# A change to a kernel

A Trainium2 kernel in raw Bass. Each change is traced through the code before it is run; then its result is given, and at the end why.

## The inputs

From the reference program:

~~~python
kernel_name = 'mk_adaln_d1_jaxref_r4_b2df3d'
~~~

The reference program's inputs, by name, type and shape:

~~~text
L0_attn_x: float32 [2, 2048, 256]
L0_attn_Wq: float32 [256, 256]
L0_attn_bq: float32 [256]
L0_attn_Aq: float32 [8, 256]
L0_attn_Bq: float32 [256, 8]
L0_attn_Wk: float32 [256, 256]
L0_attn_bk: float32 [256]
L0_attn_Ak: float32 [8, 256]
L0_attn_Bk: float32 [256, 8]
L0_attn_Wv: float32 [256, 256]
L0_attn_bv: float32 [256]
L0_attn_Av: float32 [8, 256]
L0_attn_Bv: float32 [256, 8]
L0_attn_Wo: float32 [256, 256]
L0_attn_bo: float32 [256]
L0_attn_Ao: float32 [8, 256]
L0_attn_Bo: float32 [256, 8]
L0_ffn_gate_w: float32 [8, 256]
L0_ffn_shared_gate: float32 [512, 256]
L0_ffn_shared_up: float32 [512, 256]
L0_ffn_shared_down: float32 [256, 512]
L0_ffn_r_gate: float32 [8, 512, 256]
L0_ffn_r_up: float32 [8, 512, 256]
L0_ffn_r_down: float32 [8, 256, 512]
L0_c: float32 [2, 256]
L0_wmod: float32 [256, 1536]
~~~

## The kernel

This version passes the check below. Parts that the changes do not touch are left out, as marked.

~~~python
from contextlib import ExitStack
import numpy as np
import concourse.bass as bass
from concourse import mybir
F32 = mybir.dt.float32
BF16 = mybir.dt.bfloat16
U32 = mybir.dt.uint32
ALU = mybir.AluOpType
ACT = mybir.ActivationFunctionType
AX = mybir.AxisListType
P = 128
B, S, D = 2, 2048, 256
H, DH = 16, 16
R = 8
LORA_SCALE = 2.0
F, E = 512, 8
T = B * S
HALF = D // P
FC = F // P
CH = 512
NCH = T // CH
CPB = S // CH
TPC = CH // P
NT = T // P
KT = S // P
NH = B * H
NTILE = NT + E - 1
NSLOT = NTILE * P
ZERO = 3
EPS = 1e-5
AHEAD = 2
HROWS = 4 * DH
LROWS = 2 * DH
HT = KT // 2
HS = S // 2
PAIRS = HT * CPB
LEAD = 12
UNITS = 2 * PAIRS
STACK = 16 * 8
LOWS = 16 * 6
MROWS = LOWS + 16 * 4
UQ = 2 * D // P
EARLY = 2 * CPB
SLOTS = 6
BESIDE = 8
TAGS = 4
XW = D + TAGS
RING = 3
TURN_AT = 2
NSC = 4
NX = 4
NB = 3
# ... lines 53 to 58 stand in the diff
class Region:
    def __init__(self, nc, start, end):
        self.nc, self.at, self.end = nc, start, end
    def __call__(self, name, shape, dt=F32):
        size = int(np.prod(shape[1:])) * (2 if dt == BF16 else 4)
        t = self.nc.alloc_sbuf_tensor_at(name, shape, dt, offset=self.at)
        self.at += -(-size // 32) * 32
        assert self.at <= self.end, name
        return t
class Steps:
    def __init__(self, eng, sem):
        self.eng, self.sem, self.count, self.loop = eng, sem, 0, None
    def __call__(self, ins):
        ins.then_inc(self.sem, 1)
        self.count += 1
        self.eng.wait_ge(self.sem, self.count if self.loop is None else self.loop + self.count)
    def turns(self, index, per):
        self.loop, self.first = index * per, self.count
    def close(self, trips, per):
        assert self.count == self.first + per, (self.count, self.first, per)
        self.count, self.loop = self.first + trips * per, None
class Ring:
    def __init__(self):
        self.place, self.released = {}, []
        count = {"dve": 0, "act": 0}
        for n in range(NH + 1):
            for m in range(PAIRS if n < NH else 0):
                for u in range(2):
                    self.add((n, m, u), "dve", count)
                if n and m == TURN_AT:
                    self.add((n - 1, "turned"), "act", count)
        self.add((NH - 1, "turned"), "act", count)
        self.total = count
    def add(self, what, engine, count):
        self.place[what] = len(self.released)
        count[engine] += 1
        self.released.append((engine, count[engine]))
    def bank(self, what):
        return 4 + self.place[what] % RING
    def made(self, what):
        return self.place[what] + 1
    def taken(self, what):
        return self.released[self.place[what]][1]
def buffers(name, shape, dt, region, n=2):
    return [region(f"{name}{i}", shape, dt) for i in range(n)]
def block_kernel(nc, io, out):
    with ExitStack() as ctx:
        def sem(name):
            return ctx.enter_context(nc.semaphore(name))
        ps = ctx.enter_context(nc.psum_tensor("ps", [P, 8, 512], F32))
# ... lines 109 to 111 left out
        o_dram = scratch("head_out", (NH, P, CH))
        rl_dram = scratch("inverse_sums", (NH * CPB, CH))
        n2_dram = scratch("n2_rows", (NCH, P, TPC, D))
        mod_dram = scratch("ffn_modulation", (B, 2, D))
        x1_dram = scratch("x1_rows", (NCH, P, TPC, D))
        xg_dram = scratch("biased_rows", (CPB, P, TPC, D))
        x2_dram = scratch("x2_rows", (T + P, D))
        xs_dram = scratch("sorted_in", (NSLOT, XW))
# ... lines 120 to 135 left out
        zero_row = held("zero_row", [P, XW])
        sums = held("sums", [P, CH])
        tags = held("tags", [P, NT + 1, TAGS])
        iotas = held("iotas", [P, E + NT + NTILE])
        stage_at = held.at
# ... lines 141 to 149 left out
        head_out = r("head_out_sb", [P, CH])
        prob_at = r.at
# ... lines 152 to 169 left out
        gtmp_at = r.at
        x_t = [v_all[:, KT + TPC * g:KT + TPC * (g + 1), :] for g in range(CPB)]
        x_t += [t[:] for t in buffers("x_t", [P, TPC, D], F32, r, CPB)]
        hT = buffers("hT", [P, HALF, CH], F32, r)
        qf = buffers("qf", [P, CH], F32, r, UQ)
        parts = buffers("parts", [P, 3, CH], BF16, r, SLOTS)
        stats = buffers("stats", [P, TPC, 6], F32, r)
        mv = r("mv", [P, NCH, TPC, 2])
        std = r("std", [P, NCH, TPC])
        r = Region(nc, r.at, queries_at)
# ... lines 180 to 183 left out
        rest = buffers("rest", [P, CH], F32, r, UQ)
        adapters_at = r.at
# ... lines 186 to 188 left out
        hT += [r(f"hT{n}", [P, HALF, CH]) for n in range(2, CPB)]
# ... lines 190 to 195 left out
        before = r("before", [P, P])
# ... lines 197 to 200 left out
        l_in = buffers("l_in", [P, HALF, CH], F32, r, CPB)
        o_in = buffers("o_in", [P, HALF, CH], F32, r, CPB)
        xg = buffers("xg", [P, TPC, D], F32, Region(nc, down_at, queries_at), CPB)
        o_first = buffers("o_first", [P, HALF, CH], F32, Region(nc, stage_at, stage_at + 4 * KT * D), CPB)
        r = Region(nc, stage_at, late_at)
        h2T = r("h2T", [P, HALF, T])
        after_h2T = r.at
        xg += [r(f"xg{g}", [P, TPC, D]) for g in range(CPB, NCH)]
        n2 = buffers("n2", [P, TPC, D], F32, r, NN2)
        after_n2 = r.at
        sgate = buffers("sgate", [P, CH], F32, r)
        hid = [r("hid0", [P, FC, CH])]
# ... lines 213 to 225 left out
        stats2 = buffers("stats2", [P, TPC, 6], F32, r)
        mv2 = r("mv2", [P, NCH, TPC, 2])
        std2 = r("std2", [P, NCH, TPC])
        shift2 = r("shift2", [P, NCH, TPC])
        xs = [r("xs0", [P, XW])]
        eout = buffers("eout", [P, D], F32, Region(nc, after_n2, after_n2 + 2 * 4 * CH), NX)
        r = Region(nc, after_h2T, after_n2)
        xr = buffers("xr", [P, TPC, D], F32, r)
        hid.append(r("hid1", [P, FC, CH]))
        ymod = r("ymod", [P, TPC, D])
        sc_x = buffers("sc_x", [P, XW], F32, r, NSC)
        xs += [r(f"xs{n}", [P, XW]) for n in range(1, NX)]
# ... lines 238 to 301 left out
        s_rl = sem("s_rl")
# ... lines 303 to 322 left out
        s_n2T = sem("s_n2T")
        s_h2T = sem("s_h2T")
# ... lines 325 to 329 left out
        s_route = sem("s_route")
        s_sig = sem("s_sig")
        s_scaled = sem("s_scaled")
        s_shifted = sem("s_shifted")
        s_scx = [sem(f"s_scx{u}") for u in range(NSC)]
        s_scat = [sem(f"s_scat{u}") for u in range(NSC)]
        s_xr = [sem(f"s_xr{u}") for u in range(2)]
# ... lines 337 to 341 left out
        s_x2st = [sem(f"s_x2st{u}") for u in range(2)]
# ... lines 343 to 366 left out
        rows = lambda dram, t, n: dram[bass.ds(t * P, n * P), :].rearrange("(t p) d -> p t d", p=P)
# ... lines 368 to 370 left out
        def moments(dve, step, g):
            dve.wait_ge(s_x[g], 16)
            for t in range(TPC):
# ... lines 374 to 376 left out
            for t in range(TPC):
                a = dve.bn_aggr(mv[:, g, t, :], stats[g % 2][:, t, :])
            a.then_inc(s_var, 1)
        def normalize(dve, step, g):
            dve.wait_ge(s_std, g + 1)
            step(dve.reciprocal(std[:, g, :], std[:, g, :]))
            for t in range(TPC):
# ... lines 384 to 386 left out
        def load_rows(eng, g):
            eng.dma_start(x_t[g], rows(io["x"], g * TPC, TPC)).then_inc(s_x[g], 16)
# ... lines 389 to 416 left out
        def adapt(pe, first):
            for m in range(first, first + 2):
# ... lines 419 to 422 left out
        def turn_chunk(pe, g):
            pe.wait_ge(s_norm, g + 1)
            wait(pe, s_hT, g)
            for k in range(HALF):
                for t in range(TPC):
# ... lines 428 to 442 left out
        def setup_vector(dve, step):
            def effective(first):
                dve.wait_ge(s_lora, first // 2 + 1)
                for m in range(first, first + 2):
# ... lines 447 to 487 left out
        def project_sync(sp):
            def store(g, *which):
                for o in which:
                    n, half = unit(g, o), o % 2
                    sp.wait_ge(s_qf_free, UQ + n + 1)
                    dst = qk_dram[o // 2].rearrange("s (b c) t -> c s b t", b=B)
                    b, j = g // CPB, g % CPB
                    sp.dma_start(dst[half * P:(half + 1) * P, :, b:b + 1, j * CH:(j + 1) * CH].squeeze(2),
                                 parts[n % SLOTS][:]).then_inc(s_parts[n % SLOTS], 16)
            for g in range(CPB):
                store(g, 0, 2)
            parts_stored(sp, EARLY)
            stack_high(sp, (0, 0), 0)
            store(0, 1)
            store(0, 3)
            stack_low(sp, (0, 0), 0)
            store(1, 1)
            stack_low(sp, (0, 0), 1)
            store(1, 3)
            stack_high(sp, (0, 1), 0)
            store(2, 1)
            stack_high(sp, (0, 1), 1)
            store(2, 3)
            stack_low(sp, (0, 1), 0)
            store(3, 1)
            stack_low(sp, (0, 1), 1)
            store(3, 3)
            for dst, src in late_loads:
                sp.dma_start(dst[:], src).then_inc(s_late, 16)
            for g in range(CPB, NCH - 1):
                store(g, *range(UQ))
            store(NCH - 1, 0, 1)
            maxima(sp, (0, 0))
            store(NCH - 1, 2, 3)
        def project_tensor(pe):
# ... lines 523 to 532 left out
            def modulation(c):
                wait(pe, s_mod, c - 1)
# ... lines 535 to 596 left out
        def project_scalar(act):
# ... lines 598 to 601 left out
            def modulate(g):
                act.wait_ge(s_xn_free, g + 1)
                wait(act, s_v, 1 + 2 * (g - CPB + 1))
# ... lines 605 to 609 left out
            def take(g, o):
                n = unit(g, o)
                slot, bank, scale = n % UQ, 2 + n % 2, 0.25 if o < 2 else 1.0
                act.wait_ge(s_unit, n + 1)
                act.wait_ge(s_qf_free, n + 1)
                act.activation(qf[slot][:], ps[:, bank, :], ACT.Identity, bias=bqk[:, o:o + 1], scale=scale)
                act.wait_ge(s_parts[n % SLOTS], 16 * (n // SLOTS + 1))
                act.activation(parts[n % SLOTS][:, 0, :], ps[:, bank, :], ACT.Identity, bias=bqk[:, o:o + 1],
                               scale=scale).then_inc(s_qbank_free, 1)
# ... lines 619 to 626 left out
            for g in range(CPB):
# ... lines 628 to 631 left out
                take(g, 0)
# ... lines 633 to 636 left out
                take(g, 2)
# ... lines 638 to 640 left out
            for g in range(CPB):
                if g == CPB - 1:
                    modulate(CPB)
                take(g, 1)
                if g:
                    middle(unit(g - 1, 3))
                take(g, 3)
# ... lines 648 to 651 left out
            for g in range(CPB, NCH - 1):
                modulate(g + 1)
                for o in range(UQ):
                    take(g, o)
                    middle(unit(g, o) - 1)
            for o in range(UQ):
                take(NCH - 1, o)
# ... lines 659 to 664 left out
        def project_vector(dve, step):
            dve.sem_inc(s_vbank_free, 1)
            def v(g, half):
                dve.wait_ge(s_v, 2 * g + half + 2)
                dve.tensor_tensor(v_all[:, TPC * g + 2 * half:TPC * g + 2 * half + 2, :],
# ... lines 670 to 693 left out
        def fill_ones(pool, step, p):
            for u in range(2):
                step(pool.memset(k_low[p][u * HROWS + LROWS:u * HROWS + LROWS + 2, :], 1.0))
        def project_gpsimd(pool, step):
            pool.sem_inc(s_qf_free, UQ)
            for p in range(NB):
                pool.sem_inc(s_mrows[p], 64)
                step(pool.memset(vs[p][:], 0.0))
                step(pool.memset(vs[p][:, :, DH:DH + 1], 1.0))
            fill_ones(pool, step, 0)
            pool.sem_inc(s_rows, 1)
            def remainder(n):
                pool.wait_ge(s_qbank_free, AHEAD + n + 1)
                pool.tensor_tensor(rest[n % UQ][:], qf[n % UQ][:], parts[n % SLOTS][:, 0, :],
                                   ALU.subtract).then_inc(s_rest, 1)
            def last_part(n):
                pool.wait_ge(s_mid, n + 1)
                pool.tensor_tensor(parts[n % SLOTS][:, 2, :], rest[n % UQ][:], parts[n % SLOTS][:, 1, :],
                                   ALU.subtract).then_inc(s_qf_free, 1)
            remainder(0)
            for n in range(1, EARLY):
                remainder(n)
                last_part(n - 1)
            last_part(EARLY - 1)
            for n in range(EARLY, UQ * NCH):
                remainder(n)
                if n > EARLY:
                    last_part(n - 1)
                if n == UQ * CPB + 3:
                    pool.wait_ge(s_vbank_free, 1 + 2 * CPB)
                    pool.wait_ge(s_qf_free, UQ + n)
                    fill_ones(pool, step, 1)
                    stage(pool, (0, 0))
                if n == UQ * NCH - 3:
                    split_maxima(pool, step, 0)
            last_part(UQ * NCH - 1)
        num = lambda h: NB * h[0] + h[1]
        nth = lambda h: h[0] + h[1] // NB
        buf = lambda h: h[1] % NB
        plus = lambda h, k: (h[0], h[1] + k)
        SUM_HEADS = ((0, H), (H, H + H // 2), (H + H // 2, NH))
        def sum_halves(part):
            first, last = (CPB * h for h in SUM_HEADS[part])
            n, w, at, col = last - first, CH // 2, (0, 0, P // 2)[part], (0, CH // 2, CH // 2)[part]
            return [(sums[at + h * n:at + (h + 1) * n, col:col + w], slice(first, last), slice(h * w, (h + 1) * w))
                    for h in range(2)]
        def fetch_sums(sp, part):
            sp.wait_ge(s_hstore, 16 * (SUM_HEADS[part][1] + 1))
            for dst, pairs, cols in sum_halves(part):
# ... lines 743 to 756 stand in the diff
            mine = slice(num(h) * DH, (num(h) + 1) * DH)
            for part in range(2):
                at = slice(u * HROWS + part * LROWS, u * HROWS + (part + 1) * LROWS)
                eng.dma_start(q_high[p][at, :], q_parts[0:2, mine, u * HS:(u + 1) * HS]).then_inc(done, 16)
                eng.dma_start(k_high[p][at, :], k_parts[part:part + 1].to_broadcast([2, B * D, S])[:, mine, :]
                              ).then_inc(done, 16)
        def stack_low(eng, h, u):
            p, q_parts, k_parts = buf(h), qk_dram[0], qk_dram[1]
            mine, first = slice(num(h) * DH, (num(h) + 1) * DH), u * HROWS
            eng.dma_start(q_low[p][first:first + LROWS, :], q_parts[0:3:2, mine, u * HS:(u + 1) * HS]
                          ).then_inc(s_mrows[p], 16)
            for n, part in enumerate((2, 0)):
                at = slice(first + n * DH, first + (n + 1) * DH)
                eng.dma_start(k_low[p][at, :], k_parts[part, mine, :]).then_inc(s_mrows[p], 16)
        def stack(eng, h):
            for u in range(2):
                stack_high(eng, h, u)
            for u in range(2):
                stack_low(eng, h, u)
        def maxima(sp, h):
            p = buf(h)
            sp.wait_ge(s_mb, num(h) + 1)
            for u in range(2):
                for m in range(2):
                    row = u * HROWS + LROWS + m
                    sp.dma_start(q_low[p][row:row + 1, :].rearrange("a (t c) -> a t c", t=HT),
                                 mb[p][u * HT:(u + 1) * HT, m, :]).then_inc(s_mrows[p], 16)
        def attend_sync(sp):
            parts_stored(sp, UQ * NCH)
            def head_store(h):
                sp.wait_ge(s_head, num(h) + 1)
                sp.dma_start(o_dram[bass.ds(num(h), 1)].squeeze(0), head_out[:]).then_inc(s_hstore, 16)
            def turn(h, last):
                if last >= 2:
                    sp.wait_ge(s_score, 2 * KT * num(h))
                    stack(sp, plus(h, 2))
                head_store(plus(h, -1))
                if last >= 1:
                    maxima(sp, plus(h, 1))
                prepare(num(h))
            def prepare(n):
                if n == X_AT - 1:
                    sp.wait_ge(s_gates, 1)
                    sp.dma_start(mod_dram.unsqueeze(0), rowmod[0:1, :, 1:3, :]).then_inc(s_modst, 16)
                if n == X_AT:
                    sp.wait_ge(s_modst, 16)
                    for b in range(B):
                        for v, k in ((0, 0), (0, 1), (1, 0), (1, 1)):
                            sp.dma_start(colffn[:, b, v, k:k + 1], mod_dram[b, v, k * P:(k + 1) * P].unsqueeze(1)
                                         ).then_inc(s_colffn, 16)
                    for c in range(CPB):
                        sp.dma_start(xg[c][:], rows(io["x"], (CPB + c) * TPC, TPC)).then_inc(s_xin, 16)
# ... lines 809 to 812 left out
                if n == XB_AT + 1:
                    sp.wait_ge(s_xgst, 16 * CPB)
                    for c in range(CPB):
                        sp.dma_start(xg[c][:], rows(io["x"], c * TPC, TPC)).then_inc(s_xin, 16)
                if n == FIRST_AT:
                    fetch_sums(sp, 0)
                if n == FIRST_AT + 1:
# ... lines 820 to 823 left out
                if n == FIRST_AT + 2:
                    store_inverse(sp, 0)
                if n == FIRST_AT + 3:
# ... lines 827 to 830 left out
                if n == NEXT_AT:
                    fetch_sums(sp, 1)
                if n == NEXT_AT + 2:
# ... lines 834 to 836 left out
                if n == NEXT_AT + 3:
# ... lines 838 to 852 left out
        def wait_for_places(pe, *items):
            before = [ring.released[ring.place[what] - RING] for what in items if ring.place[what] >= RING]
            for engine, semaphore in (("dve", s_ring), ("act", s_turned)):
                wait(pe, semaphore, max([n for e, n in before if e == engine], default=0))
        def max_pair(pe, h, m):
# ... lines 858 to 863 left out
            for u in range(2):
                mine = slice(u * HROWS, (u + 1) * HROWS)
                pe.matmul(ps[:, ring.bank((n, m, u)), :], q_high[p][mine, t * P:(t + 1) * P],
                          k_high[p][mine, c * CH:(c + 1) * CH], start=True, stop=True).then_inc(s_max, 1)
# ... lines 868 to 872 left out
        def attend_tensor(pe):
# ... lines 874 to 876 left out
            def scores(h, kt, i):
# ... lines 878 to 881 left out
                for n, (keys, queries) in enumerate(((k_high[p], q_high[p]), (k_low[p], q_low[p]))):
                    for u in range(2):
                        mine = slice(u * HROWS, u * HROWS + (LROWS + 2 if n else HROWS))
                        mm = pe.matmul(ps[:, 2 * i + u, :], keys[mine, kt * P:(kt + 1) * P],
                                       queries[mine, i * CH:(i + 1) * CH], start=(n == 0), stop=(n == 1))
                mm.then_inc(s_score, 1)
            def weigh(h, kt):
                if kt == 0:
                    pe.wait_ge(s_vs, num(h) + 1)
                    pe.wait_ge(s_head, num(h))
                pe.wait_ge(s_exp_free, AHEAD + 2 * KT * num(h) + 2 * kt + 2)
                for j in range(CPB):
                    mm = pe.matmul(ps[32 * j:32 * j + 32, 7, :], vs[buf(h)][:, kt, :],
                                   prob[:, kt % 2, j * CH:(j + 1) * CH], start=(kt == 0), stop=(kt == KT - 1))
                mm.then_inc(s_prob_free, 1)
            def turn(h, after):
                for kt in range(1, KT + 1 if after else KT):
                    this = (h, kt) if kt < KT else (plus(h, 1), 0)
                    following = (h, kt + 1) if kt + 1 < KT else (plus(h, 1), kt + 1 - KT)
                    first, who = LEAD + 2 * (kt - 1), plus(h, 1)
                    if first >= PAIRS:
                        first, who = first - PAIRS, plus(h, 2)
                    beside = after >= (1 if who == plus(h, 1) else 2)
                    scores(*this, 1)
                    if beside:
                        max_pair(pe, who, first)
                    if first == TURN_AT and num(who) <= NH:
                        turn_maxima(pe, plus(who, -1))
                    weigh(h, kt - 1)
                    if beside:
                        max_pair(pe, who, first + 1)
                    if after or kt + 1 < KT:
                        scores(*following, 0)
                if not after:
                    weigh(h, KT - 1)
            pe.wait_ge(s_rows, 1)
            for m in range(BESIDE, LEAD):
                max_pair(pe, (0, 1), m)
            pe.wait_ge(s_mod, 4)
            scores((0, 0), 0, 0)
            scores((0, 0), 0, 1)
            scores((0, 0), 1, 0)
            for n in range(NH):
                turn((0, n), min(NH - 1 - n, 2))
        def reduce_pair(dve, h, m):
            n, t, c = num(h), m // CPB, m % CPB
            for u in range(2):
                what = (n, m, u)
                at = u * HT + t
                dve.wait_ge(s_max, ring.made(what))
                dve.tensor_reduce(mx[n % 2][:, at, c:c + 1], ps[:, ring.bank(what), :], AX.X,
                                  ALU.max).then_inc(s_ring, 1)
        def negate(dve, n):
            dve.wait_ge(s_ring, ring.taken((n, PAIRS - 1, 1)))
            dve.tensor_reduce(mneg[:], mx[n % 2][:], AX.X, ALU.max, negate=True).then_inc(s_neg, 1)
        def attend_vector(dve, step):
            for n in range(1, NH):
                for m in range(BESIDE if n == 1 else 0, PAIRS):
# ... lines 940 to 949 stand in the diff
            act.wait_ge(s_max, ring.made(what))
            wait(act, s_mb, n)
            act.copy(turned_sb[:], ps[0:KT, ring.bank(what), 0:P]).then_inc(s_turned, 1)
        def attend_scalar(act):
            act.sem_inc(s_exp_free, AHEAD)
            act.sem_inc(s_hstore, 16)
            act.activation(std[:, 0, 0:1], eps[:, 0:1], ACT.Exp)
            act.wait_ge(s_qf_free, UQ + UQ * NCH)
            def exps(n, kt):
                act.wait_ge(s_prob_free, KT * n + kt + 1)
                for half in range(2):
                    act.wait_ge(s_score, 2 * KT * n + 2 * kt + half + 1)
                    act.activation(prob[:, kt % 2, :].rearrange("p (u c n) -> p u c n", u=2, c=2)[:, :, half, :],
                                   ps[:, 2 * half:2 * half + 2, :], ACT.Exp).then_inc(s_exp_free, 1)
            def head_copy(n):
                act.wait_ge(s_prob_free, AHEAD + KT * (n + 1))
                act.wait_ge(s_hstore, 16 * (n + 1))
                act.copy(head_out[:], ps[:, 7, :]).then_inc(s_head, 1)
            for n in range(NH):
                for kt in range(KT):
                    exps(n, kt)
                    if n and kt == 0:
                        head_copy(n - 1)
                    if n + 1 < NH and LEAD + 2 * (kt - 1) == PAIRS + TURN_AT:
                        take_turned(act, n + 1)
            head_copy(NH - 1)
        def stage(pool, h):
            n = num(h)
            pool.tensor_copy(vs[buf(h)][:, :, 0:DH],
                             v_all[:, bass.ds(n // H * KT, KT), bass.ds(n % H * DH, DH)]).then_inc(s_vs, 1)
        def split_maxima(pool, step, n):
            p = n % NB
            pool.wait_ge(s_turned, n + 1)
            pool.wait_ge(s_mrows[p], 64 + MROWS * (n // NB))
            step(pool.tensor_copy(mb[p][:, 0, :], turned_sb[:]))
            pool.tensor_tensor(mb[p][:, 1, :], turned_sb[:], mb[p][:, 0, :], ALU.subtract).then_inc(s_mb, 1)
        def attend_gpsimd(pool, step):
            pool.wait_ge(s_late, 16 * len(late_loads))
            pool.tensor_copy(zero_row[:, D:XW], tags[:, NT, :]).then_inc(s_ones, 1)
            pool.wait_ge(s_ones, 1)
            pool.wait_ge(s_vbank_free, 1 + 2 * NCH)
            padded = xs_dram.rearrange("(n p) d -> p n d", p=P)
            def zero(piece):
                pool.dma_start(padded[:, bass.ds(piece * ZERO, ZERO), :],
                               zero_row[:].unsqueeze(1).to_broadcast([P, ZERO, XW])).then_inc(s_zero, 16)
            def bias(turn, b):
                pool.wait_ge(s_xin, 16 * CPB * (turn + 1))
                for c in range(CPB):
                    hold(pool)
                    pool.tensor_tensor(xg[c][:], xg[c][:], gbo[:, bass.ds(b, 1), :].to_broadcast([P, TPC, D]),
                                       ALU.add).then_inc(s_xb, 1)
            def following(n):
# ... lines 1002 to 1004 left out
                if i < E and u == 0:
                    pool.dma_start(rgT[:, bass.ds(i, 1)], io["rgT"][:, bass.ds(i, 1)]).then_inc(s_expert, 16)
# ... lines 1007 to 1014 left out
            pool.dma_start(x2_dram[T:T + P, :], zero_row[:, 0:D]).then_inc(s_zero, 16)
# ... lines 1016 to 1025 left out
            for n in range(2, NH):
# ... lines 1027 to 1032 left out
                if n == FIRST_AT + 6:
# ... lines 1034 to 1037 left out
                if n == NEXT_AT + 6:
# ... lines 1039 to 1044 left out
        def load_heads(sp, dst, c, b, k, done):
            heads = o_dram[bass.ds(b * H + k * (H // HALF), H // HALF)]
            sp.dma_start(dst[:, k, :], heads[:, bass.ds(32 * c, 32), :][:, 0:DH, :]).then_inc(done, 16)
        def load_inverse(sp, c, b, k, done):
            inv = rl_dram.rearrange("(n j) t -> n j t", j=CPB)[bass.ds(b * H + k * (H // HALF), H // HALF)]
            sp.dma_start(l_in[c][:, k, :], inv[:, bass.ds(c, 1), :].to_broadcast([H // HALF, DH, CH])
                         ).then_inc(done, 16)
        def merge_sync(sp):
            def store_x1(g):
                sp.wait_ge(s_x1, g + 1)
                sp.dma_start(x1_dram[g], xg[g][:]).then_inc(s_x1st, 16)
            def store_n2(g):
                sp.wait_ge(s_n2, g + 1)
                sp.dma_start(n2_dram[g], n2[g % NN2][:]).then_inc(s_n2st[g % NN2], 16)
# ... lines 1059 to 1094 left out
        def gate_up(pe, g, fc):
            bank = GATE_BANK[fc % 2]
            pe.wait_ge(s_gu_free, FC * g + fc + 1)
            for w, at in ((wgT, bank), (wuT, bank + 1)):
                for k in range(HALF):
                    mm = pe.matmul(ps[:, at, :], w[:, k, fc * P:(fc + 1) * P],
                                   h2T[:, k, bass.ds(g * CH, CH)], start=(k == 0), stop=(k == 1))
# ... lines 1102 to 1110 left out
        def merge_tensor(pe):
# ... lines 1112 to 1116 left out
            def out_proj(g):
                o, w = (o_first[g], woT) if g < CPB else (o_in[g - CPB], woT1)
                pe.wait_ge(s_on, min(g + 1, CPB) if g < CPB else 2 * CPB)
                wait(pe, s_onlast, g - CPB + 1)
                wait(pe, s_x1, g - 1)
                for t in range(TPC):
# ... lines 1123 to 1126 left out
            def turn(g):
                pe.wait_ge(s_n2, g + 1)
                wait(pe, s_h2T, g)
                for k in range(HALF):
                    for t in range(TPC):
                        mm = pe.transpose(ps[:, 2 + k, t * P:(t + 1) * P], n2[g % NN2][:, t, k * P:(k + 1) * P],
                                          ident[:])
                mm.then_inc(s_n2T, 1)
            def route_logits(g):
                pe.wait_ge(s_h2T, g + 1)
                pe.wait_ge(s_lg, g + 1)
                for t in range(TPC):
                    for k in range(HALF):
                        at = g * CH + t * P
                        mm = pe.matmul(ps[:, 7, t * E:(t + 1) * E], h2T[:, k, at:at + P],
# ... lines 1142 to 1167 left out
        def merge_vector(dve, step):
# ... lines 1169 to 1176 left out
            def moments2(g):
                dve.wait_ge(s_x1, g + 1)
                for t in range(TPC):
                    st = dve.bn_stats(stats2[g % 2][:, t, :], xg[g][:, t, :])
                step(st)
                hold(dve)
                for t in range(TPC):
                    a = dve.bn_aggr(mv2[:, g, t, :], stats2[g % 2][:, t, :])
                a.then_inc(s_var2, 1)
            def factors(g):
                dve.wait_ge(s_std2, g + 1)
                step(dve.reciprocal(std2[:, g, :], std2[:, g, :]))
                dve.scalar_tensor_tensor(shift2[:, g, :], mv2[:, g, :, 0], -1.0, std2[:, g, :], ALU.mult,
                                         ALU.mult).then_inc(s_shift2, 1)
            dve.wait_ge(s_xb, NCH)
            dve.wait_ge(s_xg, 16 * CPB)
            residual(0)
            moments2(0)
            factors(0)
            invert(dve, 2)
            for g in range(1, NCH):
                residual(g)
                moments2(g)
                factors(g)
                if 2 <= g < NCH - 2:
                    divide(g - 2)
        def merge_scalar(act):
            act.sem_inc(s_lg, 1)
            def root2(g):
                act.wait_ge(s_var2, g + 1)
                act.activation(std2[:, g, :], mv2[:, g, :, 1], ACT.Sqrt, bias=eps[:, 0:1]).then_inc(s_std2, 1)
            def normalize2(g):
                act.wait_ge(s_shift2, g + 1)
                wait(act, s_n2st[g % NN2], 16 * (g // NN2))
                for t in range(TPC):
                    a = act.activation(n2[g % NN2][:, t, :], xg[g][:, t, :], ACT.Identity,
                                       bias=shift2[:, g, t:t + 1], scale=std2[:, g, t:t + 1])
                a.then_inc(s_n2, 1)
            def take(g):
                act.wait_ge(s_n2T, g + 1)
                b = g // CPB
                for k in range(HALF):
                    a = act.activation(h2T[:, k, g * CH:(g + 1) * CH], ps[:, 2 + k, :], ACT.Identity,
                                       bias=colffn[:, b, 0, k:k + 1], scale=colffn[:, b, 1, k:k + 1])
                a.then_inc(s_h2T, 1)
            def take_logits(g):
                act.wait_ge(s_lgp, g + 1)
                act.copy(logits[:, TPC * g:TPC * (g + 1), :].rearrange("p t e -> p (t e)"),
                         ps[:, 7, 0:TPC * E]).then_inc(s_lg, 1)
            act.activation(std[:, 0, 0:1], eps[:, 0:1], ACT.Sqrt)
            act.wait_ge(s_colffn, 16 * 4 * B)
# ... lines 1228 to 1238 stand in the diff
            for g in range(4, NCH):
                take(g - 2)
                root2(g)
                take_logits(g - 3)
                normalize2(g)
            shared_silu(act, 0, 0)
            take(6)
            take_logits(5)
            shared_silu(act, 0, 1)
            take(7)
            take_logits(6)
            shared_silu(act, 0, 2)
            take_logits(7)
            shared_silu(act, 0, FC - 1)
        def shared_hidden(dve, g, u, fc):
            dve.wait_ge(s_silu, FC * g + fc + 1)
            if fc == 0:
                wait(dve, s_y, g - 1)
            dve.tensor_tensor(hid[u][:, fc, :], sgate[fc % 2][:], ps[:, GATE_BANK[fc % 2] + 1, :],
                              ALU.mult).then_inc(s_gu_free, 1)
        def route_vector(dve, step):
            for fc in range(FC - 1):
                shared_hidden(dve, 0, 0, fc)
            by_tile = lambda a: a.unsqueeze(2).to_broadcast([P, NT, E])
            by_expert = lambda a: a.unsqueeze(1).to_broadcast([P, NT, E])
            less8, firsts, tiles = iotas[:, 0:E], iotas[:, E:E + NT], iotas[:, E + NT:E + NT + NTILE]
            dve.wait_ge(s_lg, NCH + 1)
            step(dve.tensor_reduce(rmax[:], logits[:], AX.X, ALU.max))
            step(dve.tensor_tensor(rt[:], logits[:], by_tile(rmax[:]), ALU.is_ge))
            step(dve.tensor_tensor(rt[:], rt[:], by_expert(less8), ALU.mult))
            step(dve.tensor_reduce(rix[:], rt[:], AX.X, ALU.min))
            dve.tensor_tensor(onehot[:], by_expert(less8), by_tile(rix[:]), ALU.is_equal).then_inc(s_oh, 1)
            shared_hidden(dve, 0, 0, FC - 1)
            merged(dve)
            dve.wait_ge(s_rank, 1)
            in_tile, totals = (ps[:, RANK_BANK, k * NT * E:(k + 1) * NT * E].rearrange("p (t e) -> p t e", e=E)
                               for k in range(2))
            a, b = ra, rb
            step(dve.tensor_copy(a[:], totals))
            for s in (1, 2, 4, 8, 16):
                dve.tensor_copy(b[:, 0:s, :], a[:, 0:s, :])
                step(dve.tensor_tensor(b[:, s:, :], a[:, s:, :], a[:, :NT - s, :], ALU.add))
                a, b = b, a
            step(dve.tensor_tensor(cmp8[:], a[:, NT - 1, :].unsqueeze(2).to_broadcast([P, E, NT]),
                                   firsts.unsqueeze(1).to_broadcast([P, E, NT]), ALU.is_gt))
            need, p, q, at = (segs[:, k, :] for k in range(4))
            step(dve.tensor_reduce(need, cmp8[:], AX.X, ALU.add))
            step(dve.tensor_copy(p, need))
            for s in (1, 2, 4):
                dve.tensor_copy(q[:, 0:s], p[:, 0:s])
                step(dve.tensor_tensor(q[:, s:], p[:, s:], p[:, :E - s], ALU.add))
                p, q = q, p
            step(dve.tensor_tensor(at, p, need, ALU.subtract))
            shared_hidden(dve, 1, 1, 0)
            step(dve.tensor_scalar(at, at, float(P), None, ALU.mult))
            step(dve.tensor_tensor(rt[:], a[:], totals, ALU.subtract))
            step(dve.tensor_tensor(rt[:], rt[:], in_tile, ALU.add))
            shared_hidden(dve, 1, 1, 1)
            step(dve.tensor_tensor(rt[:], rt[:], by_expert(at), ALU.add))
            step(dve.tensor_tensor(rt[:], rt[:], onehot[:], ALU.mult))
            step(dve.tensor_reduce(rix[:], rt[:], AX.X, ALU.add))
            dve.tensor_copy(slot[:], rix[:])
            step(dve.tensor_tensor(tcmp[:], tiles.unsqueeze(2).to_broadcast([P, NTILE, E]),
                                   p.unsqueeze(1).to_broadcast([P, NTILE, E]), ALU.is_ge))
            step(dve.tensor_reduce(tile_f[:], tcmp[:], AX.X, ALU.add))
            dve.tensor_scalar(tile_e[:], tile_f[:], float(E - 1), None, ALU.min).then_inc(s_route, 1)
        def route_scalar(act):
# ... lines 1306 to 1354 stand in the diff
            for t in range(NT + 2):
                if t < NT:
                    scale(t)
                if 1 <= t <= NT:
                    shift(t - 1)
                if t >= 2:
                    scatter(t - 2)
        def shared_tensor(pe):
            def down(g, u):
                pe.wait_ge(s_gu_free, AHEAD + FC * (g + 1))
                for t in range(TPC):
                    for fc in range(FC):
                        mm = pe.matmul(ps[:, DOWN_BANK[u] + t // 2, t % 2 * D:(t % 2 + 1) * D],
                                       hid[u][:, fc, t * P:(t + 1) * P],
                                       wdT[:, fc, :], start=(fc == 0), stop=(fc == FC - 1))
                mm.then_inc(s_y, 1)
            def gate_up_all(g):
                for fc in range(FC):
                    gate_up(pe, g, fc)
            with pe.Fori(0, NCH // 2 - 1) as i:
                for u in range(2):
                    gate_up_all(2 * i + u + 1)
                    down(2 * i + u, u)
            gate_up_all(NCH - 1)
            down(NCH - 2, 0)
            down(NCH - 1, 1)
        def shared_silu(act, g, fc):
            act.wait_ge(s_gu, FC * g + fc + 1)
            act.wait_ge(s_gu_free, FC * g + fc + 1)
            act.activation(sgate[fc % 2][:], ps[:, GATE_BANK[fc % 2], :], ACT.Silu).then_inc(s_silu, 1)
        def shared_scalar(act):
            route_scalar(act)
            with act.Fori(1, NCH) as g:
                for fc in range(FC):
                    shared_silu(act, g, fc)
        def shared_vector(dve, step):
            def hidden(g, u):
                for fc in range(FC):
                    shared_hidden(dve, g, u, fc)
            def residual(g, u, nth, b):
                dve.wait_ge(s_y, g + 1)
                step(dve.tensor_tensor(ymod[:], ps[:, DOWN_BANK[u]:DOWN_BANK[u] + 2, :].rearrange(
                                           "p c (t d) -> p (c t) d", d=D),
                                       rowmod[:, bass.ds(b, 1), 3, :].to_broadcast([P, TPC, D]), ALU.mult))
                dve.wait_ge(s_xr[u], 16 * (nth + 1))
                dve.tensor_tensor(xr[u][:], xr[u][:], ymod[:], ALU.add).then_inc(s_x2, 1)
                dve.wait_ge(s_x2, g + 2)
            dve.sem_inc(s_x2, 1)
            for fc in range(2, FC):
                shared_hidden(dve, 1, 1, fc)
            with dve.Fori(0, NCH // 2 - 1) as i:
# ... lines 1406 to 1418 left out
        def turns(eng, turn, lead, step=None):
# ... lines 1420 to 1422 left out
            with eng.Fori(0, trips - 1) as i:
# ... lines 1424 to 1434 left out
        def routed_load(sp, k):
            u = tbuf(k)
            wait(sp, s_xs_free, tnum(k) - NX + 1)
            wait(sp, s_sel, tnum(k) - NX + 1)
            sp.dma_start(xs[u][:], xs_dram[bass.ds(tnum(k) * P, P), :]).then_inc(s_xs[u], 16)
        def routed_sync(sp):
            with sp.Fori(1, NTILE // NX) as i:
# ... lines 1442 to 1447 left out
        def routed_tensor(pe):
            pe.wait_ge(s_expert, 16 * E)
            pe.wait_ge(s_expert_late, 32 * E)
            def turn_in(k):
                pe.wait_ge(s_xsc, tnum(k) + 1)
                wait(pe, s_xsT, tnum(k))
# ... lines 1454 to 1463 left out
            def gate(k):
# ... lines 1465 to 1468 left out
                wait(pe, s_esig, tnum(k) - 1)
                gate_or_up(k, gate_w, egate_bank(k), s_egate)
            def up(k):
                pe.wait_ge(s_up_w, tnum(k) + 1)
                wait(pe, s_ehT, tnum(k) - 1)
                gate_or_up(k, up_w, eup_bank(k), s_eup)
            def down(k):
# ... lines 1476 to 1478 left out
                wait(pe, s_eout, tnum(k) - 1)
                for c in range(FC):
                    mm = pe.matmul(ps[:, 6 + u, 0:D], ehT[u][:, c, :], rdT[:, bass.ds(e, 1), c, :].squeeze(1),
                                   start=(c == 0), stop=(c == FC - 1))
                mm.then_inc(s_ey, 1)
            def expert_of(k):
                return pe.value_load(tile_e[0:1, bass.ds(tnum(k), 1)], min_val=0, max_val=E - 1)
# ... lines 1486 to 1495 left out
        def routed_scalar(act):
            def silu(k):
                u = pair(k)
                act.wait_ge(s_egate, tnum(k) + 1)
                wait(act, s_ehT, tnum(k) - 1)
                act.activation(esig[u][:].rearrange("p c n -> p (c n)"), ps[:, egate_bank(k), :],
                               ACT.Silu).then_inc(s_esig, 1)
            def weights(k):
                u = pair(k)
                e = act.value_load(tile_e[0:1, bass.ds(tnum(k), 1)], min_val=0, max_val=E - 1)
                wait(act, s_egate, tnum(k) - 1)
                act.copy(gate_w[u][:], rgT[:, bass.ds(e, 1)].squeeze(1)).then_inc(s_gate_w, 1)
                wait(act, s_eup, tnum(k) - 1)
                act.copy(up_w[u][:], ruT[:, bass.ds(e, 1)].squeeze(1)).then_inc(s_up_w, 1)
# ... lines 1510 to 1514 left out
            act.wait_ge(s_route, 1)
# ... lines 1516 to 1518 left out
        def routed_vector(dve, step, last_residual):
# ... lines 1520 to 1524 left out
            def rows_in(k):
                dve.wait_ge(s_xs_free, tnum(k) + 1)
                wait(dve, s_eup, tnum(k) - 1)
                dve.tensor_copy(xsT[pair(k)][:].rearrange("p c n -> p (c n)"), ps[:, 0, 0:D]).then_inc(s_xsT, 1)
            def hidden(k):
# ... lines 1530 to 1532 left out
                wait(dve, s_ey, tnum(k) - 1)
                dve.tensor_tensor(ehT[u][:].rearrange("p c n -> p (c n)"), esig[u][:].rearrange("p c n -> p (c n)"),
                                  ps[:, eup_bank(k), :], ALU.mult).then_inc(s_ehT, 1)
            def select(k):
                u, flag = pair(k), xs[tbuf(k)][:, D + 2:D + 4]
                wait(dve, s_eout, tnum(k) - 1)
# ... lines 1539 to 1541 left out
            def index(k):
                u = tbuf(k)
                wait(dve, s_ost[u], 16 * tnth(k))
                dve.tensor_copy(cix[u][:], xs[u][:, D + 1:D + 2]).then_inc(s_ix, 1)
            def take(k):
                dve.wait_ge(s_ey, tnum(k) + 1)
                dve.wait_ge(s_sel, tnum(k) + 1)
                dve.wait_ge(s_ix, tnum(k) + 1)
                dve.tensor_tensor(eout[tbuf(k)][:], ps[:, 6 + pair(k), 0:D], gsel[pair(k)][:],
                                  ALU.mult).then_inc(s_eout, 1)
# ... lines 1552 to 1556 left out
            def turn(k):
# ... lines 1558 to 1567 left out
                if this:
                    take(this)
# ... lines 1570 to 1573 left out
        def routed_gpsimd(pool):
            for u in range(2):
                pool.wait_ge(s_x2st[u], 16 * NCH // 2)
            def gather(k):
                u = tbuf(k)
                pool.wait_ge(s_ix, tnum(k) + 1)
                wait(pool, s_out, tnum(k) - NX + 1)
                hold(pool)
                pool.indirect_dma_start(x2_in[u][:], None, x2_dram, bass.IndirectOffsetOnAxis(cix[u][:, 0:1], 0)
                                        ).then_inc(s_x2in[u], 16)
            def scatter(k):
                u = tbuf(k)
                before_k = (k[0], k[1] - 1)
                wait(pool, s_ost[tbuf(before_k)], 16 * (tnth(before_k) + 1))
                pool.wait_ge(s_out, tnum(k) + 1)
                hold(pool)
                pool.indirect_dma_start(out, bass.IndirectOffsetOnAxis(cix[u][:, 0:1], 0), eout[u][:], None
# ... lines 1591 to 1639 left out
def laid_out(a):
# ... lines 1641 to 1645 left out
    at = lambda n: a["L0_attn_" + n]
    ffn = lambda n: a["L0_ffn_" + n]
    token = (np.arange(P)[:, None] + P * np.arange(NT + 1))[:, :, None]
    return {
        "x": at("x").reshape(T, D),
        "cT": a["L0_c"].T.reshape(HALF, P, B).transpose(1, 0, 2),
        "wmod": a["L0_wmod"].reshape(HALF, P, 6 * D).transpose(1, 0, 2),
        "loA": np.stack([at("A" + n) for n in names], 1),
        "loB": np.stack([at("B" + n).T for n in names], 1),
        "wT": np.stack([by_rows(at("W" + n)) for n in names], 1),
        "bqk": np.concatenate([at("bq").reshape(HALF, P), at("bk").reshape(HALF, P)]).T,
        "bv": at("bv"),
        "bo": at("bo"),
# ... lines 1659 to 1684 left out
~~~

## The check

Each version is built for the chip and then run in the instruction-level simulator with its race detector on. The run must end, and the outputs must be finite and agree with the reference within bounds. A version can fail by a data race, a semaphore race, a deadlock, NaN or inf, wrong values, a read of memory that it has not written, or a refusal by the build. The simulator fills memory that was never written with NaN and refuses most reads of bytes that still belong to an earlier tile. The race detector takes semaphore waits and drains, with what follows from them, as order. Queue order serves between TensorE's matmuls and transposes, except in the row-tile case below; on another engine it does not order a compute instruction's write after an earlier compute instruction's read, whatever the distance. It also counts as data races, when nothing orders them, two engines on one PSUM bank and 32-partition quadrant, reads included; two matmuls from different row tiles of one tiling mode into one bank and quadrant; and two Pool instructions in which different Q7 cores both read or both write the same 16 partitions, the cores being counted from each operand's start partition. A wait on an engine's compute instruction covers its earlier compute instructions. Most reads of SBUF or PSUM bytes last written under another tensor's name are refused, padding included.

## Change 1, to the kernel above

~~~diff
--- before.py
+++ after.py
@@ -53,6 +53,7 @@
 NN2 = 3
 X_AT, XB_AT = 2, 4
 FIRST_AT, NEXT_AT = 17, 24
+PIECES = 8
 def wait(eng, semaphore, n):
     if not isinstance(n, int) or n > 0:
         eng.wait_ge(semaphore, n)
@@ -743,14 +744,15 @@
                 sp.dma_start(dst, o_dram.rearrange("n (j r) t -> (n j) r t", r=32)[pairs, DH, cols]
                              ).then_inc(s_sums, 16)
         def store_inverse(sp, part):
-            sp.wait_ge(s_rl, part + 1)
+            sp.wait_ge(s_rl, PIECES * (part + 1))
             for src, pairs, cols in sum_halves(part):
                 sp.dma_start(rl_dram[pairs, cols], src).then_inc(s_rlst, 16)
-        def invert(dve, part):
+        def invert(dve, part, first=0, last=PIECES):
             at, col = ((0, P), (0, P // 2), (P // 2, P))[part], (0, CH // 2, CH // 2)[part]
-            mine = sums[at[0]:at[1], col:col + CH // 2]
+            w = CH // 2 // PIECES
+            mine = sums[at[0]:at[1], col + first * w:col + last * w]
             dve.wait_ge(s_sums, 32 * (part + 1))
-            dve.reciprocal(mine, mine).then_inc(s_rl, 1)
+            dve.reciprocal(mine, mine).then_inc(s_rl, last - first)
         def stack_high(eng, h, u, done=None):
             done = done or s_stack[buf(h)]
             p, q_parts, k_parts = buf(h), qk_dram[0], qk_dram[1]
@@ -940,10 +942,8 @@
                     reduce_pair(dve, (0, n), m)
                     if m == 0:
                         negate(dve, n - 1)
-                    if m == 0 and n == FIRST_AT + 3:
-                        invert(dve, 0)
-                    if m == 0 and n == NEXT_AT + 3:
-                        invert(dve, 1)
+                    if m % 4 == 0 and n in (FIRST_AT + 3, NEXT_AT + 3):
+                        invert(dve, int(n == NEXT_AT + 3), m // 4, m // 4 + 1)
             negate(dve, NH - 1)
         def take_turned(act, n):
             what = (n, "turned")
@@ -1228,11 +1228,11 @@
             root2(0)
             normalize2(0)
             root2(1)
+            take(0)
             normalize2(1)
-            take(0)
             root2(2)
+            take(1)
             normalize2(2)
-            take(1)
             root2(3)
             take_logits(0)
             normalize2(3)
@@ -1306,49 +1306,52 @@
             act.wait_ge(s_oh, 1)
             act.activation(tags[:, 0:NT, 0], rmax[:], ACT.Sigmoid).then_inc(s_sig, 1)
         def shared_sync(sp):
-            sp.wait_ge(s_route, 1)
-            def load(g, u):
-                sp.dma_start(xr[u][:], x1_dram[bass.ds(g, 1)].squeeze(0)).then_inc(s_xr[u], 16)
-            def token_rows(i, u):
-                wait(sp, s_scat[u], 16 * i)
-                sp.dma_start(sc_x[u][:, 0:D], n2_dram[bass.ds(i, 1), :, u, :].squeeze(0)).then_inc(s_scx[u], 16)
-            for u in range(NSC):
-                token_rows(0, u)
-            load(0, 0)
-            load(1, 1)
-            def store(g, u):
+            def load(g):
+                wait(sp, s_x2st[g % 2], 16 * (g // 2))
+                sp.dma_start(xr[g % 2][:], x1_dram[g]).then_inc(s_xr[g % 2], 16)
+            def token_rows(g):
+                for u in range(NSC):
+                    wait(sp, s_scat[u], 16 * g)
+                    sp.dma_start(sc_x[u][:, 0:D], n2_dram[g, :, u, :]).then_inc(s_scx[u], 16)
+            def store(g):
                 sp.wait_ge(s_x2, g + 2)
-                sp.dma_start(rows(x2_dram, g * TPC, TPC), xr[u][:]).then_inc(s_x2st[u], 16)
-            with sp.Fori(0, NCH // 2 - 1) as i:
-                for u in range(2):
-                    for v in range(NSC):
-                        token_rows(2 * i + u + 1, v)
-                    store(2 * i + u, u)
-                    sp.wait_ge(s_x2st[u], 16 * (i + 1))
-                    load(2 * i + u + 2, u)
-            for v in range(NSC):
-                token_rows(NCH - 1, v)
-            store(NCH - 2, 0)
+                sp.dma_start(rows(x2_dram, g * TPC, TPC), xr[g % 2][:]).then_inc(s_x2st[g % 2], 16)
+            token_rows(0)
+            load(0)
+            load(1)
+            token_rows(1)
+            for g in range(3):
+                token_rows(2 * g + 2)
+                store(g)
+                load(g + 2)
+                token_rows(2 * g + 3)
+            store(3)
+            load(5)
             for u in range(NSC):
                 sp.wait_ge(s_scat[u], 16 * (NT // NSC))
             for n in range(NX):
                 routed_load(sp, (0, n))
-            store(NCH - 1, 1)
+            store(4)
+            load(6)
+            store(5)
+            load(7)
+            store(6)
+            store(7)
         def scatter_gpsimd(pool, step):
-            pool.wait_ge(s_route, 1)
-            pool.wait_ge(s_sig, 1)
             pool.wait_ge(s_zero, 16 * (NTILE // ZERO + 1))
             def scale(t):
                 u, b = t % NSC, t // KT
                 pool.wait_ge(s_scx[u], 16 * (t // NSC + 1))
-                pool.tensor_copy(sc_x[u][:, D:XW], tags[:, t, :])
                 pool.tensor_tensor(sc_x[u][:, 0:D], sc_x[u][:, 0:D], rowmod[:, b, 2, :], ALU.mult).then_inc(s_scaled, 1)
             def shift(t):
                 u, b = t % NSC, t // KT
+                wait(pool, s_sig, 1 - t)
                 pool.wait_ge(s_scaled, t + 1)
+                pool.tensor_copy(sc_x[u][:, D:XW], tags[:, t, :])
                 pool.tensor_tensor(sc_x[u][:, 0:D], sc_x[u][:, 0:D], rowmod[:, b, 1, :], ALU.add).then_inc(s_shifted, 1)
             def scatter(t):
                 u = t % NSC
+                wait(pool, s_route, 1 - t)
                 pool.wait_ge(s_shifted, t + 1)
                 pool.indirect_dma_start(xs_dram, bass.IndirectOffsetOnAxis(slot[:, t:t + 1], 0), sc_x[u][:],
                                         None).then_inc(s_scat[u], 16)
~~~

### Trace

1. Hunks in order.
 - Constants: `PIECES = 8`.
 - `store_inverse`/`invert`: `s_rl` thresholds become `PIECES * (part + 1)`. `invert` takes a column piece of `sums`, and its increment is `last - first`.
 - `attend_vector`: one `invert` per head becomes eight pieces at `m % 4 == 0`, heads 20 and 27.
 - `merge_scalar`: `take(0)` moves before `normalize2(1)` and `take(1)` before `normalize2(2)`. This touches PSUM banks 2 and 3, `h2T`, `n2`, `s_n2T`, `s_h2T` and `s_n2`.
 - `shared_sync`: the start wait on `s_route` goes, the Fori is unrolled, and `load`, `store`, `token_rows` and `routed_load` are reordered. It touches `xr`, `sc_x`, `xs`, `s_xr`, `s_x2st`, `s_scx`, `s_scat`.
 - `scatter_gpsimd`: the waits on `s_route` and `s_sig` move into `scatter(0)` and `shift(0)`, and the tag copy moves from `scale` to `shift`.

2. Pieces: w = 512//2//8 = 32 columns. PAIRS = 8*4 = 32, so m = 0, 4, ..., 28 gives pieces 0..7, covering 256 columns. Parts 0, 1 and 2 add 8 each, and the thresholds are 8, 16 and 24. `invert(dve, 2)` covers columns 256:512 with `then_inc(s_rl, 8)`. The Trainium skill speaks of compute increments of 1. The simulator's view of 8 on one instruction is not stated, and the count itself matches. All increments come from the Vector queue and each wait needs the full sum of its part, so no different set of increments meets it.

3. Can `store_inverse(sp, 0)` in `prepare(19)` deadlock, now that its last piece sits at (20, 28)? Before it, `turn` runs `maxima(sp, (0, 20))`, which waits for `s_mb` >= 21. That needs `negate(20)`, issued at n = 21, m = 0, after every piece of n = 20. So the Vector queue has passed the pieces already. Piece 0 waits for `s_sums` >= 32 from `prepare(17)`, as the old whole call did. For head 27 the fetch is in `prepare(24)`, again three heads before. The line `sp.wait_ge(s_mb, num(h) + 1)` closes it.

4. `take(0)` before `normalize2(1)`: it waits for `s_n2T` >= 1. The transposes `turn(0)` wait for `s_n2` >= 1, supplied by `normalize2(0)`, already issued. `root2(1)` still precedes `take(0)`, so the Vector queue's `factors(1)` is not held. `turn(1)` waits for `s_h2T` >= 1 and so cannot come before `turn(0)`. `take(1)` needs `turn(1)`, hence `s_n2` >= 2, from `normalize2(1)`, which precedes it. The rest of the tensor order is left out, but both takes already preceded the next `root2`.

5. Overlays for the moved takes: `h2T` at `stage_at` covers `o_first`. `take(0)` writes bytes 0..2047 of `o_first[0]`, read by `out_proj(0)`. `turn(0)` needs `s_n2`, which follows `residual(0)` and so `out_proj(0)`, making `s_n2T` >= 1 cover it. `normalize2(3)` reuses `n2[0]` after `take(0)` and the wait on `s_n2st[0]`. Clean.

6. Pool: `shift(0)` has `wait(pool, s_sig, 1)` before `tensor_copy(..., tags[:, t, :])`, and `scatter(0)` has `wait(pool, s_route, 1)` before reading `slot`. Later t give 1 - t <= 0 and rely on the earlier wait in the same queue. The tag copy lands in D:XW, the token DMA in 0:D. The previous scatter of that buffer is finished because `scale(t)` waited on `s_scx[u]`, whose DMA waited on `s_scat[u]`. The copy precedes the add that raises `s_shifted`, so the scatter's wait covers it on the semaphore rule of the check. Closed.

7. Sync unrolled: loads 0, 1, then 2, 3, 4 inside g = 0..2, then 5, 6, 7; stores 0..7 in order. `load(2)` needs `s_x2st[0]` >= 16 from `store(0)`; `load(5)` needs `s_x2st[1]` >= 32 from stores 1 and 3; `load(7)` needs 48, adding store 5. Token rows 0..7 all appear. `token_rows(1)`, u = 3, needs scatter(3), issued at t = 5; scales 4 and 5 need rows (1, 0) and (1, 1), issued first. The last waits of 16*8 follow all token rows. `routed_load` comes after them, so `xs_dram` is complete. No cycle.

8. What did the removed `sp.wait_ge(s_route, 1)` order? Layout from `after_h2T`, in bytes: `xg[4..7]` take 0..16383 and `n2[0..2]` take 16384..28671. The second region puts `xr` at 0..8191, `hid1` at 8192..16383 and `ymod` at 16384..20479. Each `sc_x` is 260*4 = 1040, rounded to 1056, so four take 20480..24703. That is all of `n2[1]` (20480..24575) and the first 128 bytes of `n2[2]`.

9. Last readers of `n2[1]`: g = 7, since 7 % 3 = 1. They are `store_n2(7)` and the transposes in `turn(7)`, `pe.transpose(ps[:, 2 + k, ...], n2[g % NN2][:, t, ...], ident[:])`. `turn(7)` waits for `s_n2` >= 8 and `s_h2T` >= 7. The latter comes from `take(6)`, issued after `shared_silu(act, 0, 0)`, which is after `normalize2(7)`. Formerly `s_route` followed `s_lg` >= 9, hence `take_logits(7)`, `route_logits(7)` and `turn(7)`, so it guarded the reads.

10. Does anything printed replace it? `token_rows(0)` has `wait(sp, s_scat[u], 0)`, which emits nothing, and then writes `sc_x[u][:, 0:D]`. Sync must have waited for stored `n2_dram` rows in left-out lines of `merge_sync`, but a finished `store_n2(7)` proves only `normalize2(7)`, not the tensor read. No printed Sync wait names `s_n2T`, `s_h2T` or `s_lg`. Lines 1059 to 1094 could hold one; none is shown. DMA and tensor engine are otherwise unordered, so `sc_x[0..3]` can be written while `turn(7)` reads `n2[1]`.

11. `xr` loads over `xg[4]` and `xg[5]`: their scalar readers precede `s_n2`, and the vector readers precede `s_shift2`. The `x1` stores must be complete before `x1_dram` is read. `xs[1..3]` over `n2[2]` are loaded after all scatters, hence after `s_route`. `rowmod` was read by Sync's `prepare` after `s_gates`, and Sync feeds `s_scx`. These are clean.

12. Ranking: the single fault found is the unguarded reuse of `n2[1]` as `sc_x` by `token_rows(0)`, a write against the reads of `turn(7)`. Unless an unseen Sync wait covers the transposes, the race detector should report it before any value is compared. The forecast is a data race.

Verdict before the run: it fails with a data race (chance of passing: 30 in 100).

### Result

The version failed with a data race.

~~~text
RaceCondition: Single-core race (core 0)
WRITE(sc_x0_192) without proper synchronization with prior op READ(n21_157) which is PE instruction #8617, but this WRITE is only synchronized with PE instructions through #8592. The current op is SDMA packets on HWDGE queue of SP (qSPDynamicHW) engines 0,1,2,3,4,5,6,7,8,9,10,11,12,13,14,15 (#761 on engine 0).
Prior Instruction I-12865 :  PE Matmult wait:S[s_h2T]>=7 out=[dt.float32@ps_set+1024:[[4096, 128], [1, 128]]] in=[dt.float32@ident_49_set:[[128, 128], [1, 128]], dt.float32@n21_157_set:[[1024, 128], [1, 128]]] start_tensor_calc=True stop_tensor_calc=True is_transpose=True tile_size=(128, 128) tile_position=(0, 0) 
Current Instruction I-1153 :  SP DMACopy out=[dt.float32@sc_x0_192_set:[[260, 128], [1, 256]]] in=[dt.float32@n2_rows_set:[[1024, 128], [1, 256]]] queue=qSPDynamicHW mode=Copy oob_is_err=True cce_op=AluOpType.bypass single_packet=False ant_dge_precooked=True  update:S[s_scx0]+=16
~~~

## Trying a fix

Steps 8 to 10 found this fault. The message's READ of `n21` is a transpose of `turn(7)`, identified by `S[s_h2T]>=7`, PE #8617. The WRITE of `sc_x0` with `s_scx0` is from `token_rows(0)`, ordered only after PE #8592. Sync needs `s_n2T` at `NCH`, raised by that turn's last transpose.

~~~diff
--- before.py
+++ after.py
@@ -1317,4 +1317,5 @@
                 sp.wait_ge(s_x2, g + 2)
                 sp.dma_start(rows(x2_dram, g * TPC, TPC), xr[g % 2][:]).then_inc(s_x2st[g % 2], 16)
+            sp.wait_ge(s_n2T, NCH)
             token_rows(0)
             load(0)
~~~

`turn` raises `s_n2T` once per group, on its last transpose, so the count `NCH` covers every TensorE read of `n2[1]`. `turn(7)` also waited for `s_n2` at 8, so the reads of `xg[4]` and `xg[5]` by `normalize2` are covered. The removed `s_route` wait came later than this one, so no cycle should arise. The risk left is another reuse that `s_route` guarded through left-out lines, or a later fault hidden by this one. Chance of passing: 87 in 100.

The patched version passed the check.

The pass confirms that `sp.wait_ge(s_n2T, NCH)` closes the only race reported; the patched version was not run on a chip. The patch cures the fault. Sync's first loads give up an overlap with `turn(7)`, while the rest of the early start before `s_route` stays. No second place needed mending for the check. The hunks passed together, so none is proven alone, nor is the order in left-out lines.

## Why change 1 failed

The deciding rule comes from the code's overlay of two names and from the check: a DMA that reuses bytes under a new name must be ordered, by semaphore waits or drains and what follows from them, after the last engine read under the old one. Before the change, `s_route` gave it, since it followed `dve.wait_ge(s_lg, NCH + 1)`, hence `take_logits(7)`, `route_logits(7)` and `turn(7)`.

A chip could be harmed: its engines are ordered only by semaphores, so `turn(7)` may transpose token rows of group 0, giving wrong `h2T`.

The trace in hindsight. Steps 8 to 10 decided it and hold: the byte overlay, the reader `turn(7)`, and the first wait that emits nothing. Recounted: `sc_x` takes 4 * 1056 = 4224 bytes, 20480..24703; 7 % 3 = 1; `s_lg` reaches 1 + 8 = 9. Step 10 left open a wait in the left-out lines of `merge_sync`; the message settles that no such wait covered the transposes of `turn(7)`. Step 2's doubt about an increment of 8 on one instruction is settled for the simulator only, as the patched version keeps it and passes. Steps 3 to 7 and 11 are consistent with that pass; step 4 leaned partly on unprinted tensor order.

To carry over. When a start wait is removed or moved later to let a DMA run early, list every buffer the DMA overwrites through an overlay, find the last accesses under the old name on each engine, and name the remaining wait, or chain of waits, that covers them. A finished store of the same buffer does not by itself cover a TensorE read.
